# Residual kept whole in SBUF for the final mix, with new carving of the freed weight area, single-count store and load semaphores, and earlier weight squares on the scalar engine

A Trainium2 kernel in raw Bass, reviewed for correctness before it was run.

## The reference

~~~python
import numpy as np
import jax
import jax.numpy as jnp
def _softmax(x, axis=-1):
    return jax.nn.softmax(x, axis=axis)
def _gelu(x):
    return jax.nn.gelu(x, approximate=True)
def _silu(x):
    return jax.nn.silu(x)
def _sigmoid(x):
    return jax.nn.sigmoid(x)
def _layernorm(x, axis=-1, eps=1e-05):
    m = jnp.mean(x, axis=axis, keepdims=True)
    v = jnp.var(x, axis=axis, keepdims=True)
    return (x - m) / jnp.sqrt(v + eps)
def _scatter_add(tgt, idx, src, axis=0):
    return tgt.at[idx].add(src)
def _segment_sum(src, seg, n):
    return jax.ops.segment_sum(src, seg, n)
kernel_name = 'mk_adaln_ffn_d1_seqx_r4_ca6032'
def setup_inputs(seed: int=0):
    np.random.seed(seed)
    _w = jnp.asarray
    def _rec_inputs():
        import jax
        import jax.numpy as jnp
        _rk = jax.random.key(seed)
        x = -0.0003929 + 0.9999 * jax.random.normal(jax.random.fold_in(_rk, 1), (8, 512, 256), jnp.float32)
        _lenS = 512 - jax.random.randint(jax.random.fold_in(_rk, 7), (8,), 0, max(1, 512 // 4) + 1, jnp.int32)
        _lenS2 = 512 - jax.random.randint(jax.random.fold_in(_rk, 8), (8,), 0, max(1, 512 // 4) + 1, jnp.int32)
        cond_256 = -0.0209273 + 1.04763 * jax.random.normal(jax.random.fold_in(_rk, 11), (8, 64), jnp.float32)
        return (x, cond_256)
    x, cond_256 = _rec_inputs()
    def _L0_cond_setup():
        import jax, jax.numpy as jnp
        import numpy as np
        EPS = 1e-08
        def hamilton(q1, q2):
            w1, x1, y1, z1 = (q1[..., i, :] for i in range(4))
            w2, x2, y2, z2 = (q2[..., i, :] for i in range(4))
            w = w1 * w2 - x1 * x2 - y1 * y2 - z1 * z2
            x = w1 * x2 + x1 * w2 + y1 * z2 - z1 * y2
            y = w1 * y2 - x1 * z2 + y1 * w2 + z1 * x2
            z = w1 * z2 + x1 * y2 - y1 * x2 + z1 * w2
            return jnp.stack([w, x, y, z], axis=-2)
        def _normalize(q):
            return q / jnp.sqrt(jnp.sum(q * q, axis=0, keepdims=True) + EPS)
        key = jax.random.key(seed)
        k1, k2, k3, k4 = jax.random.split(key, 4)
        B, T, d_model = (4, 1024, 256)
        quat_dim = d_model // 4
        x = jax.random.normal(k1, (B, T, d_model), dtype=jnp.float32)
        q_left = jax.random.normal(k2, (4, quat_dim), dtype=jnp.float32)
        q_right = jax.random.normal(k3, (4, quat_dim), dtype=jnp.float32)
        spectral_gate = jax.random.uniform(k4, (1, 1, 1, quat_dim), dtype=jnp.float32)
        return {'x': x, 'q_left': q_left, 'q_right': q_right, 'spectral_gate': spectral_gate}
    _L0_cond_all = _L0_cond_setup()
    _L0_cond_in = {k: v for k, v in _L0_cond_all.items() if k in ('q_right', 'spectral_gate')}
    del _L0_cond_all
    def _L0_ffn_setup():
        import jax, jax.numpy as jnp
        import numpy as np
        D_IN, D_H, D_OUT = (256, 256, 256)
        D_MOE = 1024
        N_EXPERTS = 8
        TOP_K = 2
        key = jax.random.key(seed)
        ks = jax.random.split(key, 10)
        s = lambda d: 1.0 / np.sqrt(d)
        x = jax.random.normal(ks[0], (2, 512, D_IN), dtype=jnp.float32)
        W_in = jax.random.normal(ks[1], (D_IN, D_H), dtype=jnp.float32) * s(D_IN)
        b_in = jnp.zeros((D_H,), jnp.float32)
        W_gate = jax.random.normal(ks[2], (D_H, N_EXPERTS), dtype=jnp.float32) * s(D_H)
        b_gate = jnp.zeros((N_EXPERTS,), jnp.float32)
        W1 = jax.random.normal(ks[3], (N_EXPERTS, D_H, D_MOE), dtype=jnp.float32) * s(D_H)
        b1 = jnp.zeros((N_EXPERTS, D_MOE), jnp.float32)
        W2 = jax.random.normal(ks[4], (N_EXPERTS, D_MOE, D_H), dtype=jnp.float32) * s(D_MOE)
        b2 = jnp.zeros((N_EXPERTS, D_H), jnp.float32)
        W_out = jax.random.normal(ks[5], (D_H, D_OUT), dtype=jnp.float32) * s(D_H)
        b_out = jnp.zeros((D_OUT,), jnp.float32)
        return {'x': x, 'W_in': W_in, 'b_in': b_in, 'W_gate': W_gate, 'b_gate': b_gate, 'W1': W1, 'b1': b1, 'W2': W2, 'b2': b2, 'W_out': W_out, 'b_out': b_out}
    _L0_ffn_all = _L0_ffn_setup()
    _L0_ffn_in = {k: v for k, v in _L0_ffn_all.items() if k in ('W_in', 'b_in', 'W_gate', 'b_gate', 'W1', 'b1', 'W2', 'b2', 'W_out', 'b_out')}
    del _L0_ffn_all
    return {'x': x, 'cond_256': cond_256, 'L0_cond_q_right': _L0_cond_in['q_right'], 'L0_cond_spectral_gate': _L0_cond_in['spectral_gate'], 'L0_ffn_W_in': _L0_ffn_in['W_in'], 'L0_ffn_b_in': _L0_ffn_in['b_in'], 'L0_ffn_W_gate': _L0_ffn_in['W_gate'], 'L0_ffn_b_gate': _L0_ffn_in['b_gate'], 'L0_ffn_W1': _L0_ffn_in['W1'], 'L0_ffn_b1': _L0_ffn_in['b1'], 'L0_ffn_W2': _L0_ffn_in['W2'], 'L0_ffn_b2': _L0_ffn_in['b2'], 'L0_ffn_W_out': _L0_ffn_in['W_out'], 'L0_ffn_b_out': _L0_ffn_in['b_out']}
def reference(x, cond_256, L0_cond_q_right, L0_cond_spectral_gate, L0_ffn_W_in, L0_ffn_b_in, L0_ffn_W_gate, L0_ffn_b_gate, L0_ffn_W1, L0_ffn_b1, L0_ffn_W2, L0_ffn_b2, L0_ffn_W_out, L0_ffn_b_out):
    import jax
    import jax.numpy as jnp
    def _L0_cond_ref(x, q_left, q_right, spectral_gate):
        import jax, jax.numpy as jnp
        import numpy as np
        EPS = 1e-08
        def hamilton(q1, q2):
            w1, x1, y1, z1 = (q1[..., i, :] for i in range(4))
            w2, x2, y2, z2 = (q2[..., i, :] for i in range(4))
            w = w1 * w2 - x1 * x2 - y1 * y2 - z1 * z2
            x = w1 * x2 + x1 * w2 + y1 * z2 - z1 * y2
            y = w1 * y2 - x1 * z2 + y1 * w2 + z1 * x2
            z = w1 * z2 + x1 * y2 - y1 * x2 + z1 * w2
            return jnp.stack([w, x, y, z], axis=-2)
        def _normalize(q):
            return q / jnp.sqrt(jnp.sum(q * q, axis=0, keepdims=True) + EPS)
        B, T, d_model = x.shape
        quat_dim = d_model // 4
        x_quat = x.reshape(B, T, 4, quat_dim)
        x_spectral = jnp.fft.fft(x_quat, axis=1)
        x_filtered = jnp.fft.ifft(x_spectral * spectral_gate, axis=1).real.astype(x.dtype)
        q_left_n = _normalize(q_left)
        q_right_n = _normalize(q_right)
        conj_sign = jnp.array([1.0, -1.0, -1.0, -1.0], dtype=x.dtype)[:, None]
        q_right_conj = q_right_n * conj_sign
        x_right = hamilton(x_filtered, q_right_conj)
        x_rotated = hamilton(q_left_n, x_right)
        return x_rotated.reshape(B, T, d_model)
    def _L0_ffn_ref(x, W_in, b_in, W_gate, b_gate, W1, b1, W2, b2, W_out, b_out):
        import jax, jax.numpy as jnp
        import numpy as np
        D_IN, D_H, D_OUT = (256, 256, 256)
        D_MOE = 1024
        N_EXPERTS = 8
        TOP_K = 2
        B, S, _ = x.shape
        h = x @ W_in + b_in
        t = h.reshape(B * S, -1)
        logits = t @ W_gate + b_gate
        probs = jax.nn.softmax(logits, axis=-1)
        topv, topi = jax.lax.top_k(probs, TOP_K)
        topv = topv / jnp.sum(topv, axis=-1, keepdims=True)
        route = jnp.zeros_like(probs).at[jnp.arange(t.shape[0])[:, None], topi].set(topv)
        mid = jax.nn.relu(jnp.einsum('nd,edh->neh', t, W1) + b1)
        eout = jnp.einsum('neh,ehd->ned', mid, W2) + b2
        moe_out = jnp.einsum('ne,ned->nd', route, eout)
        out = moe_out.reshape(B, S, -1) @ W_out + b_out
        return out
    x = x + _L0_ffn_ref(_L0_cond_ref(x, cond_256, L0_cond_q_right, L0_cond_spectral_gate), L0_ffn_W_in, L0_ffn_b_in, L0_ffn_W_gate, L0_ffn_b_gate, L0_ffn_W1, L0_ffn_b1, L0_ffn_W2, L0_ffn_b2, L0_ffn_W_out, L0_ffn_b_out)
    return x
_drawn_inputs = setup_inputs
def setup_inputs(seed=0):
    import zlib
    import numpy as np
    out = dict(_drawn_inputs(seed))
    spreads = {'L0_ffn_b_in': (0.0, 0.1),
     'L0_ffn_b_gate': (0.0, 0.1),
     'L0_ffn_b1': (0.0, 0.1),
     'L0_ffn_b2': (0.0, 0.1),
     'L0_ffn_b_out': (0.0, 0.1)}
    factors = {}
    for name, (base, spread) in spreads.items():
        noise = np.random.default_rng([zlib.crc32(name.encode()), seed]).standard_normal(out[name].shape)
        drawn = base * np.exp(spread * noise) if base else spread * noise
        out[name] = jnp.asarray(drawn.astype(out[name].dtype))
    for name, factor in factors.items():
        out[name] = (out[name] * factor).astype(out[name].dtype)
    return out
~~~

## The kernel before

This version passed the check below.

Parts that the change does not touch are left out, as marked.

~~~python
import concourse.bass as bass
from concourse import mybir
from contextlib import ExitStack
RMAX = bass.bass_isa.ReduceOp.max
def moe_program(nc, x, cond, q_right, gate, W_in, b_in, W_gate, b_gate, W1, b1, W2, b2, W_out, b_out, out):
    f32, f16, i32 = mybir.dt.float32, mybir.dt.float16, mybir.dt.int32
    ALU, ACT, AX = mybir.AluOpType, mybir.ActivationFunctionType, mybir.AxisListType
    P = 128
    N, D = x.shape
    E, _, F = W1.shape
    KD, KF = D // P, F // P
    NT = N // P
    K = 2
    TS = 256
    H = TS // P
    NTILE = (K * N + E * (TS - 1)) // TS
    NA = NTILE * H
    CH = D // 4
    NCOND = cond.shape[0]
    XG = 4
    OB = 8
    zbuf = nc.dram_tensor("z_by_token", (N, D), f32, kind="Internal").ap()
    ybuf = nc.dram_tensor("y_by_choice", (K * N + NTILE * TS, D), f32, kind="Internal").ap()
    ctx = ExitStack()
    with ctx:
        def sb(name, shape, dt):
            return ctx.enter_context(nc.sbuf_tensor(name, shape, dt))
        def sem(name):
            return ctx.enter_context(nc.semaphore(name))
        bank = [ctx.enter_context(nc.psum_tensor(f"bank{i}", [P, 512], f32)) for i in range(8)]
        FB = [bank[i] for i in (0, 1, 6, 7)]
        XB = [bank[i] for i in (2, 3)]
        YB = [bank[i] for i in (4, 5)]
# ... lines 34 to 50 left out
        b2b = sb("b2b", [P, E, D], f32)
        boutb = sb("boutb", [P, D], f32)
        wout = sb("wout", [P, KD, D], f32)
        lq = sb("lq", [P, 4, 4], f32)
# ... lines 55 to 80 left out
        cnti = sb("cnti", [P, 2, E], i32)
        slot = sb("slot", [P, K, NT], f32)
        sloti = sb("sloti", [P, 3, K, NT], i32)
        slotab = sb("slotab", [P, 2, K, NT], f32)
# ... lines 85 to 103 left out
        cbits = sb("cbits", [P, 3, 2, E], i32)
        b1p = sb("b1p", [P, E, KF], f32)
        b1sq = sb("b1sq", [P, E, KF], f32)
        junk = sb("junk", [P, 2048], f16)
        zst = w1s[:, E - 2].bitcast(f32).rearrange("p l k f -> p (l k f)").rearrange("p (s c) -> p s c", s=4)
        zj = w2s[:, E - 2, 0].rearrange("p k d -> p (k d)")[:, 0:2 * D]
        RAW = KD * F
        region = sb("region", [P, 4 * RAW + 2 * XG * D], f32)
        raw1 = region[:, 0:2 * RAW].rearrange("p (s k f) -> p s k f", s=2, k=KD)
        raw2 = region[:, 2 * RAW:4 * RAW].rearrange("p (s k f) -> p s k f", s=2, k=KF)
        xin = region[:, 4 * RAW:4 * RAW + 2 * XG * D].rearrange("p (s t d) -> p s t d", s=2, t=XG)
        gx = region[:, 4 * RAW:4 * RAW + 2 * H * D].rearrange("p (s h d) -> p s h d", s=2, h=H)
        ysb = region[:, 4 * RAW + 2 * H * D:4 * RAW + 4 * H * D].rearrange("p (s h d) -> p s h d", s=2, h=H)
        midf = region[:, 0:KF * TS].rearrange("p (b c) -> p b c", b=4)
        xs = region[:, KF * TS:(KF + 2 * KD) * TS].bitcast(f16).rearrange("p (s l k t) -> p s l k t", s=2, l=2, k=KD)
        mids = region[:, (KF + 2 * KD) * TS:(3 * KF + 2 * KD) * TS].bitcast(f16).rearrange(
            "p (s l b c) -> p s l b c", s=2, l=2, b=4)
        CT = 2
        NS = NT // CT
        SL = 4
        fin = w1s[:].bitcast(f32).rearrange("p e l k f -> p (e l k f)")
        def fin_cut(at, n, pattern, **sizes):
            return fin[:, at * D:(at + n) * D].rearrange(pattern, **sizes)
        yin = fin_cut(0, SL * CT * K, "p (s t k d) -> p s t k d", s=SL, t=CT, k=K)
        xfin = fin_cut(16, SL * CT, "p (s t d) -> p s t d", s=SL, t=CT)
        xb = fin_cut(24, SL * CT, "p (s t d) -> p s t d", s=SL, t=CT)
        osb = fin_cut(32, SL * CT, "p (s t d) -> p s t d", s=SL, t=CT)
        ztok = fin_cut(40, 2 * CT, "p (s t d) -> p s t d", s=2, t=CT)
        y1r = fin_cut(44, 2 * CT, "p (s t d) -> p s t d", s=2, t=CT)
        zt = fin_cut(48, 2 * CT, "p (s t k c) -> p s t k c", s=2, t=CT, k=KD)
        s_q, s_win, s_small, s_late = sem("q_loaded"), sem("win_loaded"), sem("small_loaded"), sem("late_loaded")
        s_x = [sem(f"x_loaded{i}") for i in range(2)]
        s_w1 = [sem(f"w1_loaded{i}") for i in range(2)]
        s_w2 = [sem(f"w2_loaded{i}") for i in range(2)]
        s_const = sem("constants_ready")
        s_pc = sem("pool_chain")
        s_lr = sem("quaternion_tables_ready")
        s_dc = sem("dve_chain")
        s_ac = sem("act_chain")
        s_rep = sem("bias_replicas_ready")
        s_n2 = sem("norm_squares_ready")
        s_root = sem("norm_roots_ready")
        s_rt = sem("rotation_ready")
        s_btp = sem("biases_transposed")
        s_bt = sem("biases_copied")
        s_wep = sem("wefft_product")
        s_we = sem("wefft_copied")
        s_wgp = sem("gate_product")
        s_wg = sem("gate_copied")
        s_xtp = sem("x_transposed")
        s_xt = sem("xt_copied")
        s_zpr, s_zc, s_zsq = sem("z_and_logits_product"), sem("z_copied"), sem("z_squared")
        s_zst = [sem(f"z_stored{i}") for i in range(4)]
# ... lines 157 to 165 left out
        s_xm = sem("z_norm_ready")
        s_xa = sem("z_norm_max_ready")
        s_sq1, s_sq2 = sem("w1_squared"), sem("w2_squared")
        s_sp, s_s = sem("norms_product"), sem("powers_ready")
        s_wh, s_wl = sem("weights_high"), sem("weights_low")
        s_bsq = sem("b1_squared")
        s_tab = sem("tables_ready")
        s_g = [sem(f"rows_gathered{i}") for i in range(2)]
        s_tp = sem("rows_transposed")
        s_xh, s_xl = sem("rows_high"), sem("rows_low")
        s_mp = sem("mid_product")
        s_mf = sem("mid_relu")
        s_mh, s_mq = sem("mid_high"), sem("mid_split")
        s_yp, s_ys = sem("y_product"), sem("y_ready")
        s_sc = [sem(f"rows_scattered{i}") for i in range(2)]
        s_yi = [sem(f"pairs_loaded{i}") for i in range(SL)]
        s_y1 = sem("first_choice_scaled")
        s_z = sem("choices_mixed")
        s_zp = sem("mix_transposed")
        s_zt = sem("mix_copied")
        s_op = sem("out_product")
        s_xb = sem("x_plus_bias")
        s_o = sem("out_ready")
        s_st = [sem(f"out_stored{i}") for i in range(SL)]
        block = ctx.enter_context(nc.Block())
        x_t = x.rearrange("(t p) d -> p t d", p=P)
        out_t = out.rearrange("(t p) d -> p t d", p=P)
        z_t = zbuf.rearrange("(t p) d -> p t d", p=P)
        y_t = ybuf[0:K * N, :].rearrange("(t p k) d -> p t k d", p=P, k=K)
        NG = NT // XG
        NB = NT * K // OB
        def quarter(e, i):
            if i < 2:
                return raw1[:, e % 2, i, :], w1s[:, e, 0, i, :], w1s[:, e, 1, i, :], s12[:, e, 0:1].bitcast(f32)
            k = slice((i - 2) * KF // 2, (i - 1) * KF // 2)
            return tuple(a.rearrange("p k d -> p (k d)") for a in (raw2[:, e % 2, k], w2s[:, e, 0, k], w2s[:, e, 1, k])
                         ) + (s12[:, e, 1:2].bitcast(f32),)
        def later(i, n):
            return not isinstance(i, int) or i >= n
        def tiles(eng, step):
            for a in range(4):
                step(a, a % 2, a // 2)
            with eng.Fori(2, NTILE // 2) as j:
                step(j * 2, 0, j)
                step(j * 2 + 1, 1, j)
            step(NTILE - 1, 0, NTILE // 2)
        def combine(eng, step):
            for i in range(SL):
                step(i, i, 0)
            with eng.Fori(1, NS // SL) as j:
                for q in range(SL):
                    step(j * SL + q, q, j)
        @block.sync
        def _(sp):
            for half in range(2):
                rows = slice(half * CH, (half + 1) * CH)
                with nc.allow_non_contiguous_dma(reason="a few hundred words, one per channel"):
                    sp.dma_start(qsrc[rows, 0:4], q_right.rearrange("c q -> q c")).then_inc(s_q, 16)
# ... lines 224 to 232 left out
            def load_x(g):
                if g >= 2:
                    sp.wait_ge(s_xtp, XG // 2 * (g - 1))
                sp.dma_start(xin[:, g % 2], x_t[:, g * XG:(g + 1) * XG, :]).then_inc(s_x[g % 2], 16)
            def load_w1(e):
                if e >= 2:
# ... lines 239 to 241 left out
            def load_w2(e):
                if e >= 2:
                    sp.wait_ge(s_sq2, e - 1)
                    sp.wait_ge(s_wl, 4 * (e - 1))
                sp.dma_start(raw2[:, e % 2], W2[e].rearrange("(k p) f -> p k f", p=P)).then_inc(s_w2[e % 2], 16)
            load_w2(0)
            load_x(0)
            load_x(1)
            load_w1(1)
            load_w2(1)
            for g in range(2, NG):
                load_x(g)
                if g % 2 == 0:
                    load_w1(g // 2 + 1)
                    load_w2(g // 2 + 1)
            for e in range(NG // 2 + 1, E):
                load_w1(e)
                load_w2(e)
            sp.dma_start(wout[:], W_out.rearrange("(k p) n -> p k n", p=P)).then_inc(s_late, 16)
            sp.dma_start(b2b[:].rearrange("p e d -> p (e d)"),
                         b2.rearrange("e d -> (e d)").partition_broadcast(P)).then_inc(s_late, 16)
            sp.dma_start(boutb[:], b_out.partition_broadcast(P)).then_inc(s_late, 16)
            sp.wait_ge(s_mp, 4 * NTILE)
            for i in range(SL):
                sp.dma_start(xfin[:, i], x_t[:, i * CT:(i + 1) * CT, :]).then_inc(s_yi[i], 16)
            sp.wait_ge(s_sc[0], 16 * H * ((NTILE + 1) // 2))
            sp.wait_ge(s_sc[1], 16 * H * (NTILE // 2))
            def load(i, slot):
                sp.wait_ge(s_z, i - (SL - 1))
                sp.wait_ge(s_xb, i - (SL - 1))
                sp.dma_start(yin[:, slot], y_t[:, bass.ds(i * CT, CT)]).then_inc(s_yi[slot], 16)
                sp.dma_start(xfin[:, slot], x_t[:, bass.ds(i * CT, CT), :]).then_inc(s_yi[slot], 16)
            def store(i, slot):
                sp.wait_ge(s_o, i + 1)
                sp.dma_start(out_t[:, bass.ds(i * CT, CT), :], osb[:, slot]).then_inc(s_st[slot], 16)
            for i in range(SL):
                sp.dma_start(yin[:, i], y_t[:, i * CT:(i + 1) * CT]).then_inc(s_yi[i], 16)
            with sp.Fori(0, NS // SL - 1) as j:
                for q in range(SL):
                    load(j * SL + (q + SL), q)
                    store(j * SL + q, q)
            for i in range(NS - SL, NS):
                store(i, i % SL)
            for slot in range(SL):
                sp.wait_ge(s_st[slot], 16 * (NS // SL))
        @block.gpsimd
        def _(pool):
            chain = [0]
            def link(ins):
                chain[0] += 1
                ins.then_inc(s_pc, 1)
                pool.wait_ge(s_pc, chain[0])
            g = nc.gpsimd
            link(g.memset(ident[:], 0.0))
            g.affine_select(out=ident[:], in_=ident[:], compare_op=ALU.not_equal, fill=1.0, base=0,
                            pattern=[[-1, P]], channel_multiplier=1)
            link(g.memset(mask[:], 0.0))
            link(g.affine_select(out=mask[:], in_=mask[:], compare_op=ALU.not_equal, fill=1.0, base=0,
                                 pattern=[[-1, CH]], channel_multiplier=1))
            link(g.affine_select(out=mask[:], in_=mask[:], compare_op=ALU.not_equal, fill=1.0, base=-CH,
                                 pattern=[[-1, CH]], channel_multiplier=1))
            link(g.memset(before[:], 0.0))
            link(g.affine_select(out=before[:], in_=before[:], compare_op=ALU.is_ge, fill=1.0, base=0,
                                 pattern=[[-1, P]], channel_multiplier=1))
            g.memset(ones[:], 1.0)
            g.memset(ones16[:], 1.0)
            g.iota(iota_row[:], [[1, P]], base=0, channel_multiplier=0, allow_small_or_imprecise_dtypes=True)
            g.iota(iota_e[:], [[1, E]], base=-E, channel_multiplier=0, allow_small_or_imprecise_dtypes=True)
# ... lines 310 to 317 left out
            for i in range(NT // 2):
                pool.wait_ge(s_zc, i + 1)
                pool.dma_start(z_t[:, 2 * i:2 * i + 2, :], zst[:, i % 4].rearrange("p (t d) -> p t d", t=2)
                               ).then_inc(s_zst[i % 4], 16)
            pool.wait_ge(s_xm, 1)
            g.partition_all_reduce(xmax[:, 1:2], xmax[:, 0:1], P, RMAX).then_inc(s_xa, 1)
            for b in range(NB):
                pool.wait_ge(s_ohe, b + 1)
                if b >= 2:
                    pool.wait_ge(s_ohp, b - 1)
                k, t = divmod(b * OB, NT)
                for part in range(2):
                    last = g.tensor_tensor(oha[:, b % 2, :, part, :], ohc[:, b % 2],
                                           choice_id[:, part, k, t:t + OB].unsqueeze(2).to_broadcast([P, OB, NA]),
                                           ALU.mult)
                last.then_inc(s_oh, 1)
            def gather(a):
                for h in range(H):
                    at = src[:, 1, a * H + h:a * H + h + 1]
                    g.indirect_dma_start(out=gx[:, a % 2, h, :], out_offset=None, in_=zbuf,
                                         in_offset=bass.IndirectOffsetOnAxis(ap=at, axis=0)).then_inc(s_g[a % 2], 16)
            def scatter(a):
                pool.wait_ge(s_ys, a + 1)
                for h in range(H):
                    at = dst[:, a * H + h:a * H + h + 1]
                    g.indirect_dma_start(out=ybuf, out_offset=bass.IndirectOffsetOnAxis(ap=at, axis=0),
                                         in_=ysb[:, a % 2, h, :], in_offset=None).then_inc(s_sc[a % 2], 16)
            pool.wait_ge(s_idx, 1)
            for q in range(4):
                pool.wait_ge(s_zst[q], 16 * (NT // 8))
            gather(0)
            gather(1)
            for a in range(NTILE):
                if a + 2 < NTILE:
                    pool.wait_ge(s_tp, a + 1)
                    gather(a + 2)
                if a:
                    scatter(a - 1)
            scatter(NTILE - 1)
            def add_bias(i, slot, j):
                pool.wait_ge(s_yi[slot], (j + 1) * 32)
                if later(i, SL):
                    pool.wait_ge(s_o, i - (SL - 1))
                g.tensor_tensor(xb[:, slot], xfin[:, slot], boutb[:].unsqueeze(1).to_broadcast([P, CT, D]),
                                ALU.add).then_inc(s_xb, 1)
            combine(pool, add_bias)
        @block.scalar
        def _(act):
            s = nc.scalar
            act.wait_ge(s_n2, 1)
            s.activation(nrm[:, 1, :], nrm[:, 0, :], ACT.Sqrt).then_inc(s_root, 1)
            def z_squares(i):
                act.wait_ge(s_zc, i + 1)
                if i:
                    act.wait_ge(s_zsq, i)
                s.activation(zj[:], zst[:, i % 4], ACT.Square, accum_out=xss[:, i:i + 1]).then_inc(s_zsq, 1)
            def w1_squares(e):
                act.wait_ge(s_w1[e % 2], 16 * (e // 2 + 1))
                if e:
                    act.wait_ge(s_sq2, e)
                s.activation(junk[:], raw1[:, e % 2].rearrange("p k f -> p (k f)"), ACT.Square,
                             accum_out=wss[:, e, 0:1]).then_inc(s_sq1, 1)
            def w2_squares(e):
                act.wait_ge(s_w2[e % 2], 16 * (e // 2 + 1))
                act.wait_ge(s_sq1, e + 1)
                s.activation(junk[:], raw2[:, e % 2].rearrange("p k f -> p (k f)"), ACT.Square,
                             accum_out=wss[:, e, 1:2]).then_inc(s_sq2, 1)
            def piece(e, i):
                if i == 0:
                    act.wait_ge(s_s, e + 1)
                    if e == E - 2:
                        for q in range(4):
                            act.wait_ge(s_zst[q], 16 * (NT // 8))
                raw, high, _, scale = quarter(e, i)
                s.activation(high, raw, ACT.Copy, scale=scale).then_inc(s_wh, 1)
                if i == 2 and e + 1 < E:
                    w1_squares(e + 1)
                if i == 3 and e + 1 < E:
                    w2_squares(e + 1)
            w1_squares(0)
            w2_squares(0)
            for i in range(4):
                piece(0, i)
            for i in range(NT // 2):
                piece(1 + i // 4, i % 4)
                if i:
                    z_squares(i - 1)
            z_squares(NT // 2 - 1)
            piece(5, 0)
            act.wait_ge(s_ml, 1)
            s.activation(lg[:], t3[:], ACT.Exp).then_inc(s_exp, 1)
            for e in range(5, E):
                for i in range(1 if e == 5 else 0, 4):
                    if e == E - 1 and i == 0:
                        act.wait_ge(s_ohp, NB)
                    piece(e, i)
            act.wait_ge(s_tab, 1)
            act.wait_ge(s_wl, 4 * (E - 1) + 2)
            def rows_high(a, par):
                act.wait_ge(s_tp, a + 1)
                s.activation(xs[:, par, 0].rearrange("p k t -> p (k t)"), XB[par][:], ACT.Copy,
                             scale=sx[:, 0:1].bitcast(f32)).then_inc(s_xh, 1)
            def tile(a, par, j):
                e = act.value_load(tile_e[0:1, bass.ds(a, 1)], min_val=0, max_val=E - 1)
                for b in range(4):
                    act.wait_ge(s_mp, a * 4 + (b + 1))
                    if later(a, 1):
                        act.wait_ge(s_mq, a * 4 + (b - 3))
                    for c in range(2):
                        m = s.activation(midf[:, b, c * TS:(c + 1) * TS], FB[b][:, c * TS:(c + 1) * TS], ACT.Relu,
                                         bias=b1p[:, bass.ds(e, 1), 2 * b + c:2 * b + c + 1].rearrange("p e c -> p (e c)"),
                                         scale=cbits[:, 0, 1, bass.ds(e, 1)].bitcast(f32))
                    m.then_inc(s_mf, 1)
                if not isinstance(a, int) or a < NTILE - 1:
                    rows_high(a + 1, 1 - par)
            rows_high(0, 0)
            tiles(act, tile)
            def copy_mix(i, par):
                act.wait_ge(s_zp, i + 1)
                if later(i, 2):
                    act.wait_ge(s_op, i - 1)
                s.activation(zt[:, par].rearrange("p t k c -> p (t k c)"), bank[par][:], ACT.Copy).then_inc(s_zt, 1)
            def scale_first(i, slot, j):
                act.wait_ge(s_yi[slot], (j + 1) * 32)
                if later(i, 2):
                    act.wait_ge(s_z, i - 1)
                for t in range(CT):
                    m = s.activation(y1r[:, slot % 2, t, :], yin[:, slot, t, 0, :], ACT.Copy,
                                     scale=route[:, 0, bass.ds(i * CT + t, 1)])
                m.then_inc(s_y1, 1)
                if later(i, 1):
                    copy_mix(i - 1, (slot + 1) % 2)
            combine(act, scale_first)
            copy_mix(NS - 1, (NS - 1) % 2)
        @block.vector
        def _(dve):
            v = nc.vector
            chain = [0]
            def link(ins):
                chain[0] += 1
                ins.then_inc(s_dc, 1)
                dve.wait_ge(s_dc, chain[0])
            def bc(ap, shape):
                return ap.to_broadcast(shape)
            dve.wait_ge(s_q, 16 * 6)
            link(v.tensor_tensor(qsq[:, 0:4 + NCOND], qsrc[:, 0:4 + NCOND], qsrc[:, 0:4 + NCOND], ALU.mult))
            v.tensor_reduce(nrm[:, 2, 0:1], qsq[:, 0:4], AX.X, ALU.add)
            link(v.tensor_reduce(nrm[:, 2, 1:2], qsq[:, 4:4 + NCOND], AX.X, ALU.add))
            v.tensor_scalar(nrm[:, 0, :], nrm[:, 2, :], 1e-8, None, ALU.add).then_inc(s_n2, 1)
            LQ = [[0, -1, -2, -3], [1, 0, -3, 2], [2, 3, 0, -1], [3, -2, 1, 0]]
            RQ = [[0, 1, 2, 3], [-1, 0, -3, 2], [-2, 3, 0, -1], [-3, -2, 1, 0]]
            for table, first, signs in ((lq, 4, LQ), (rq, 0, RQ)):
                for i in range(4):
                    for j in range(4):
                        q = signs[i][j]
                        last = v.tensor_scalar(table[:, i, j:j + 1], qsrc[:, first + abs(q):first + abs(q) + 1],
                                               -1.0 if q < 0 else 1.0, None, ALU.mult)
            last.then_inc(s_lr, 1)
            dve.wait_ge(s_lr, 1)
            for m in range(4):
                to = coef if m == 0 else ctmp
                link(v.tensor_tensor(to[:], bc(lq[:, :, m:m + 1], [P, 4, 4]), bc(rq[:, m:m + 1, :], [P, 4, 4]),
                                     ALU.mult))
# ... lines 481 to 492 left out
            for half in range(2):
                rows = slice(half * CH, (half + 1) * CH)
                for k in range(KD):
                    last = v.tensor_tensor(rt[rows, k, :].rearrange("p (i c) -> p i c", i=4),
                                           bc(mask[rows, :].unsqueeze(1), [CH, 4, CH]),
                                           bc(coef[rows, 2 * k + half, :].unsqueeze(2), [CH, 4, CH]), ALU.mult)
            last.then_inc(s_rt, 1)
            dve.wait_ge(s_btp, 1)
            v.tensor_copy(bT[:], bank[7][:, 0:E * KF + KD]).then_inc(s_bt, 1)
            dve.wait_ge(s_bt, 1)
            v.tensor_copy(binrep[:], bc(bT[:, E * KF:E * KF + KD].unsqueeze(2), [P, KD, P])).then_inc(s_rep, 1)
            def x_pair(i):
                dve.wait_ge(s_xtp, i + 1)
# ... lines 506 to 508 left out
            def z_pair(i):
# ... lines 510 to 513 left out
                v.tensor_tensor(zst[:, i % 4].rearrange("p (t d) -> p t d", t=2),
                                bank[i % 2][:].rearrange("p (t d) -> p t d", t=2),
                                bc(binb[:].unsqueeze(1), [P, 2, D]), ALU.add).then_inc(s_zc, 1)
            def powers(e):
                dve.wait_ge(s_sp, e + 1)
# ... lines 519 to 555 left out
            def wide(i):
                return bc(mx[:, i, :].unsqueeze(2), T3)
            def ie():
                return bc(iota_e[:].unsqueeze(1), T3)
            dve.wait_ge(s_zsq, NT // 2)
            v.tensor_reduce(xmax[:, 0:1], xss[:], AX.X, ALU.max).then_inc(s_xm, 1)
            dve.wait_ge(s_zpr, NT // 2)
            dve.wait_ge(s_wg, 1)
            link(v.tensor_tensor(lg[:], bank[6][:, 0:NT * E].rearrange("p (t e) -> p t e", t=NT),
                                 bc(bg[:].unsqueeze(1), T3), ALU.add))
            link(v.tensor_reduce(col(0), lg[:], AX.X, ALU.max))
            v.tensor_tensor(t3[:], lg[:], wide(0), ALU.subtract).then_inc(s_ml, 1)
# ... lines 568 to 597 left out
            link(v.tensor_tensor(sv[:], sv[:], rk[:, 0], ALU.add))
            link(v.tensor_tensor(sv[:], sv[:], bc(cnt[:, 3, :].unsqueeze(2), [P, E, NT]), ALU.add))
            for k in range(K):
                link(v.tensor_tensor(t3[:], oh[:, k], sv[:].rearrange("p e t -> p t e"), ALU.mult))
                link(v.tensor_reduce(slot[:, k, :], t3[:], AX.X, ALU.add))
            piece(5, 2)
            link(v.tensor_copy(sloti[:, 0], slot[:]))
            link(v.tensor_scalar(sloti[:, 1], sloti[:, 0], P.bit_length() - 1, None, ALU.logical_shift_right))
            link(v.tensor_scalar(sloti[:, 2], sloti[:, 0], P - 1, None, ALU.bitwise_and))
# ... lines 607 to 609 left out
            for b in range(NB):
                k, t = divmod(b * OB, NT)
                if b >= 2:
                    dve.wait_ge(s_oh, b - 1)
                    dve.wait_ge(s_ohp, b - 1)
                v.tensor_tensor(ohc[:, b % 2], iota_row[:, 0:NA].unsqueeze(1).to_broadcast([P, OB, NA]),
                                slotab[:, 0, k, t:t + OB].unsqueeze(2).to_broadcast([P, OB, NA]),
                                ALU.is_equal).then_inc(s_ohe, 1)
                v.tensor_tensor(ohb[:, b % 2], iota_row[:].unsqueeze(1).to_broadcast([P, OB, P]),
                                slotab[:, 1, k, t:t + OB].unsqueeze(2).to_broadcast([P, OB, P]),
                                ALU.is_equal).then_inc(s_ohu, 1)
                if b % 2:
# ... lines 622 to 644 left out
            v.tensor_tensor(b1p[:], bT[:, 0:E * KF].rearrange("p (e c) -> p e c", e=E),
                            bc(cbits[:, 2, 1, :].bitcast(f32).unsqueeze(2), [P, E, KF]),
                            ALU.mult).then_inc(s_tab, 1)
            link(v.tensor_tensor(te[:, 0], bc(iota_row[0:1, 0:NTILE].unsqueeze(2), [1, NTILE, E]),
                                 bc(cnt[0:1, 1, :].unsqueeze(1), [1, NTILE, E]), ALU.is_ge))
            link(v.tensor_reduce(te[:, 1, :, 0], te[:, 0], AX.X, ALU.add))
            link(v.tensor_scalar(tile_e[:], te[:, 1, :, 0], float(E - 1), None, ALU.min))
# ... lines 652 to 666 left out
            def y_out(a, par, before):
                e = dve.value_load(tile_e[0:1, bass.ds(a, 1)], min_val=0, max_val=E - 1)
                dve.wait_ge(s_yp, a + 1)
                if later(a, 2):
                    dve.wait_ge(s_sc[par], before * (16 * H))
                for h in range(H):
                    last = v.scalar_tensor_tensor(ysb[:, par, h, :], YB[par][:, h * D:(h + 1) * D],
                                                  cbits[:, 1, 1, bass.ds(e, 1)].bitcast(f32),
                                                  b2b[:, bass.ds(e, 1), :].rearrange("p e d -> p (e d)"),
                                                  ALU.mult, ALU.add)
                last.then_inc(s_ys, 1)
            def tile(a, par, j):
                for b in range(4):
                    dve.wait_ge(s_mf, a * 4 + (b + 1))
                    v.tensor_copy(mids[:, par, 0, b, :], midf[:, b, :]).then_inc(s_mh, 1)
                    dve.wait_ge(s_mh, a * 4 + (b + 1))
                    v.tensor_tensor(mids[:, par, 1, b, :], midf[:, b, :], mids[:, par, 0, b, :],
                                    ALU.subtract).then_inc(s_mq, 1)
                if not isinstance(a, int) or a < NTILE - 1:
                    rows_low(a + 1, 1 - par)
                if later(a, 1):
                    y_out(a - 1, 1 - par, j if par else j - 1)
            rows_low(0, 0)
            tiles(dve, tile)
            y_out(NTILE - 1, 0, NTILE // 2)
            def finish(i, slot, j):
                dve.wait_ge(s_op, i + 1)
                dve.wait_ge(s_xb, i + 1)
                if later(i, SL):
                    dve.wait_ge(s_st[slot], j * 16)
                v.tensor_tensor(osb[:, slot].rearrange("p t d -> p (t d)"), bank[2 + slot % 2][:],
                                xb[:, slot].rearrange("p t d -> p (t d)"), ALU.add).then_inc(s_o, 1)
            def mix(i, slot, j):
                dve.wait_ge(s_yi[slot], (j + 1) * 32)
                dve.wait_ge(s_y1, i + 1)
                if later(i, 2):
                    dve.wait_ge(s_zp, i - 1)
                for t in range(CT):
                    last = v.scalar_tensor_tensor(ztok[:, slot % 2, t, :], yin[:, slot, t, 1, :],
                                                  route[:, 1, bass.ds(i * CT + t, 1)], y1r[:, slot % 2, t, :],
                                                  ALU.mult, ALU.add)
                last.then_inc(s_z, 1)
                if later(i, 2):
                    finish(i - 2, (slot - 2) % SL, j if slot >= 2 else j - 1)
            combine(dve, mix)
            finish(NS - 2, SL - 2, NS // SL - 1)
            finish(NS - 1, SL - 1, NS // SL - 1)
        @block.tensor
        def _(pe):
            mm, tr = nc.tensor.matmul, nc.tensor.transpose
            NR = E * KF + KD
            pe.wait_ge(s_const, 1)
            pe.wait_ge(s_small, 16 * 4)
            tr(bank[7][:, 0:NR], brow[:], ident[0:NR, 0:NR]).then_inc(s_btp, 1)
            def x_pair(i):
                g = 2 * i // XG
                pe.wait_ge(s_x[g % 2], 16 * (g // 2 + 1))
                if i >= 2:
                    pe.wait_ge(s_xt, i - 1)
                for t in range(2):
                    for k in range(KD):
                        last = tr(bank[4 + i % 2][:, (t * KD + k) * P:(t * KD + k + 1) * P],
                                  xin[:, g % 2, (2 * i + t) % XG, k * P:(k + 1) * P], ident[:])
                last.then_inc(s_xtp, 1)
            def norms(e):
                pe.wait_ge(s_sq2, e + 1)
                if e:
                    pe.wait_ge(s_s, e)
                mm(bank[2][:, 2 * e:2 * e + 2], ones[:], wss[:, e], start=True, stop=True).then_inc(s_sp, 1)
            def z_pair(i):
# ... lines 737 to 786 left out
            for b in range(NB):
                pe.wait_ge(s_oh, b + 1)
                pe.wait_ge(s_ohu, b + 1)
                for q in range(OB):
                    last = mm(bank[7][:, 0:2 * NA], ohb[:, b % 2, q, :],
                              oha[:, b % 2, q].rearrange("p a c -> p (a c)"),
                              start=(b == 0 and q == 0), stop=(b == NB - 1 and q == OB - 1))
                last.then_inc(s_ohp, 1)
                if b == NB - 3:
                    norms(7)
            def rows_t(a, par, j):
                pe.wait_ge(s_g[par], (j + 1) * (16 * H))
                if later(a, 2):
                    pe.wait_ge(s_xl, a - 1)
                for k in range(KD):
# ... lines 802 to 805 left out
            def w1_at(e, l, k, c):
                return w1s[:, bass.ds(e, 1), l, k, c * P:(c + 1) * P].rearrange("p e f -> p (e f)")
            def w2_at(e, l, c):
                return w2s[:, bass.ds(e, 1), l, c, :].rearrange("p e f -> p (e f)")
            def first_layer(a, par, e):
                pe.wait_ge(s_xl, a + 1)
                for b in range(4):
                    if later(a, 1):
                        pe.wait_ge(s_mf, a * 4 + (b - 3))
                    for c in range(2):
# ... lines 816 to 823 left out
            def second_layer(a, par, e):
                if later(a, 2):
                    pe.wait_ge(s_ys, a - 1)
                for b in range(4):
                    pe.wait_ge(s_mq, a * 4 + (b + 1))
                    for c in range(2):
                        f = 2 * b + c
                        for l, w in ((0, 0), (1, 0), (0, 1)):
                            for h in range(H):
                                last = mm(YB[par][:, h * D:(h + 1) * D],
                                          mids[:, par, l, b, c * TS + h * P:c * TS + (h + 1) * P], w2_at(e, w, f),
                                          start=(f == 0 and l == 0 and w == 0 and h == 0),
                                          stop=(f == KF - 1 and w == 1), skip_group_check=True)
                last.then_inc(s_yp, 1)
            def expert(a):
                return pe.value_load(tile_e[0:1, bass.ds(a, 1)], min_val=0, max_val=E - 1)
            def tile(a, par, j):
                first_layer(a, par, expert(a))
                if not isinstance(a, int) or a < NTILE - 1:
                    rows_t(a + 1, 1 - par, j + par)
                if later(a, 1):
                    second_layer(a - 1, 1 - par, expert(a - 1))
            rows_t(0, 0, 0)
# ... lines 847 to 850 left out
            def project(i, par):
                pe.wait_ge(s_zt, i + 1)
                if later(i, 2):
                    pe.wait_ge(s_o, i - 1)
                for t in range(CT):
                    for k in range(KD):
                        last = mm(bank[2 + par][:, t * D:(t + 1) * D], zt[:, par, t, k, :], wout[:, k, :],
                                  start=(k == 0), stop=(k == KD - 1))
                last.then_inc(s_op, 1)
            def mix_t(i, slot, j):
                pe.wait_ge(s_z, i + 1)
                if later(i, 2):
                    pe.wait_ge(s_zt, i - 1)
                for t in range(CT):
                    for k in range(KD):
                        last = tr(bank[slot % 2][:, (t * KD + k) * P:(t * KD + k + 1) * P],
                                  ztok[:, slot % 2, t, k * P:(k + 1) * P], ident[:])
                last.then_inc(s_zp, 1)
                if later(i, 1):
                    project(i - 1, (slot + 1) % 2)
            combine(pe, mix_t)
            project(NS - 1, (NS - 1) % 2)
_ARGS = ['x', 'cond_256', 'L0_cond_q_right', 'L0_cond_spectral_gate', 'L0_ffn_W_in', 'L0_ffn_b_in', 'L0_ffn_W_gate',
         'L0_ffn_b_gate', 'L0_ffn_W1', 'L0_ffn_b1', 'L0_ffn_W2', 'L0_ffn_b2', 'L0_ffn_W_out', 'L0_ffn_b_out']
def kernel(**inputs):
# ... lines 876 to 881 left out
    for name in _ARGS:
# ... lines 883 to 888 left out
        args.append(nc.dram_tensor(f"in_{name}", a.shape, _mybir.dt.from_np(a.dtype), kind="ExternalInput").ap())
    shape = _np.shape(inputs['x'])
    out = nc.dram_tensor("out_0", (shape[0] * shape[1], shape[2]), _mybir.dt.float32, kind="ExternalOutput").ap()
# ... lines 892 to 895 left out
~~~

## The change

The final phase used to stream the residual `x` through four slots, add the bias into a second buffer and build the output in a third. The new version loads all of `x` into `xall` as soon as the first-layer products are finished. GpSimd adds `b_out` in place, VectorE adds the projection in place, and stores leave straight from `xall`, so slot hand-backs and several semaphores disappear. On ScalarE, the squares of the next expert's weights move one quarter earlier, so that its norms and scales are ready sooner.

~~~diff
--- before.py
+++ after.py
@@ -123,15 +123,13 @@
         SL = 4
         fin = w1s[:].bitcast(f32).rearrange("p e l k f -> p (e l k f)")
         def fin_cut(at, n, pattern, **sizes):
             return fin[:, at * D:(at + n) * D].rearrange(pattern, **sizes)
-        yin = fin_cut(0, SL * CT * K, "p (s t k d) -> p s t k d", s=SL, t=CT, k=K)
-        xfin = fin_cut(16, SL * CT, "p (s t d) -> p s t d", s=SL, t=CT)
-        xb = fin_cut(24, SL * CT, "p (s t d) -> p s t d", s=SL, t=CT)
-        osb = fin_cut(32, SL * CT, "p (s t d) -> p s t d", s=SL, t=CT)
-        ztok = fin_cut(40, 2 * CT, "p (s t d) -> p s t d", s=2, t=CT)
-        y1r = fin_cut(44, 2 * CT, "p (s t d) -> p s t d", s=2, t=CT)
-        zt = fin_cut(48, 2 * CT, "p (s t k c) -> p s t k c", s=2, t=CT, k=KD)
+        xall = fin_cut(0, NT, "p (t d) -> p t d", t=NT)
+        yin = fin_cut(NT, SL * CT * K, "p (s t k d) -> p s t k d", s=SL, t=CT, k=K)
+        ztok, y1r = (fin_cut(NT + SL * CT * K + i * 2 * CT, 2 * CT, "p (s t d) -> p s t d", s=2, t=CT)
+                     for i in range(2))
+        zt = fin_cut(NT + SL * CT * K + 4 * CT, 2 * CT, "p (s t k c) -> p s t k c", s=2, t=CT, k=KD)
         s_q, s_win, s_small, s_late = sem("q_loaded"), sem("win_loaded"), sem("small_loaded"), sem("late_loaded")
         s_x = [sem(f"x_loaded{i}") for i in range(2)]
         s_w1 = [sem(f"w1_loaded{i}") for i in range(2)]
         s_w2 = [sem(f"w2_loaded{i}") for i in range(2)]
@@ -185,9 +183,10 @@
         s_zt = sem("mix_copied")
         s_op = sem("out_product")
         s_xb = sem("x_plus_bias")
         s_o = sem("out_ready")
-        s_st = [sem(f"out_stored{i}") for i in range(SL)]
+        s_xf = sem("residual_loaded")
+        s_st = sem("out_stored")
         block = ctx.enter_context(nc.Block())
         x_t = x.rearrange("(t p) d -> p t d", p=P)
         out_t = out.rearrange("(t p) d -> p t d", p=P)
         z_t = zbuf.rearrange("(t p) d -> p t d", p=P)
@@ -261,30 +260,28 @@
             sp.dma_start(b2b[:].rearrange("p e d -> p (e d)"),
                          b2.rearrange("e d -> (e d)").partition_broadcast(P)).then_inc(s_late, 16)
             sp.dma_start(boutb[:], b_out.partition_broadcast(P)).then_inc(s_late, 16)
             sp.wait_ge(s_mp, 4 * NTILE)
-            for i in range(SL):
-                sp.dma_start(xfin[:, i], x_t[:, i * CT:(i + 1) * CT, :]).then_inc(s_yi[i], 16)
+            for c in range(4):
+                t = slice(c * NT // 4, (c + 1) * NT // 4)
+                sp.dma_start(xall[:, t], x_t[:, t, :]).then_inc(s_xf, 16)
             sp.wait_ge(s_sc[0], 16 * H * ((NTILE + 1) // 2))
             sp.wait_ge(s_sc[1], 16 * H * (NTILE // 2))
             def load(i, slot):
                 sp.wait_ge(s_z, i - (SL - 1))
-                sp.wait_ge(s_xb, i - (SL - 1))
                 sp.dma_start(yin[:, slot], y_t[:, bass.ds(i * CT, CT)]).then_inc(s_yi[slot], 16)
-                sp.dma_start(xfin[:, slot], x_t[:, bass.ds(i * CT, CT), :]).then_inc(s_yi[slot], 16)
-            def store(i, slot):
+            def store(i):
                 sp.wait_ge(s_o, i + 1)
-                sp.dma_start(out_t[:, bass.ds(i * CT, CT), :], osb[:, slot]).then_inc(s_st[slot], 16)
+                sp.dma_start(out_t[:, bass.ds(i * CT, CT), :], xall[:, bass.ds(i * CT, CT)]).then_inc(s_st, 16)
             for i in range(SL):
                 sp.dma_start(yin[:, i], y_t[:, i * CT:(i + 1) * CT]).then_inc(s_yi[i], 16)
             with sp.Fori(0, NS // SL - 1) as j:
                 for q in range(SL):
                     load(j * SL + (q + SL), q)
-                    store(j * SL + q, q)
+                    store(j * SL + q)
             for i in range(NS - SL, NS):
-                store(i, i % SL)
-            for slot in range(SL):
-                sp.wait_ge(s_st[slot], 16 * (NS // SL))
+                store(i)
+            sp.wait_ge(s_st, 16 * NS)
         @block.gpsimd
         def _(pool):
             chain = [0]
             def link(ins):
@@ -354,13 +351,12 @@
                 if a:
                     scatter(a - 1)
             scatter(NTILE - 1)
             def add_bias(i, slot, j):
-                pool.wait_ge(s_yi[slot], (j + 1) * 32)
-                if later(i, SL):
-                    pool.wait_ge(s_o, i - (SL - 1))
-                g.tensor_tensor(xb[:, slot], xfin[:, slot], boutb[:].unsqueeze(1).to_broadcast([P, CT, D]),
+                t = bass.ds(i * CT, CT)
+                g.tensor_tensor(xall[:, t], xall[:, t], boutb[:].unsqueeze(1).to_broadcast([P, CT, D]),
                                 ALU.add).then_inc(s_xb, 1)
+            pool.wait_ge(s_xf, 16 * 4)
             combine(pool, add_bias)
         @block.scalar
         def _(act):
             s = nc.scalar
@@ -389,11 +385,11 @@
                         for q in range(4):
                             act.wait_ge(s_zst[q], 16 * (NT // 8))
                 raw, high, _, scale = quarter(e, i)
                 s.activation(high, raw, ACT.Copy, scale=scale).then_inc(s_wh, 1)
+                if i == 1 and e + 1 < E:
+                    w1_squares(e + 1)
                 if i == 2 and e + 1 < E:
-                    w1_squares(e + 1)
-                if i == 3 and e + 1 < E:
                     w2_squares(e + 1)
             w1_squares(0)
             w2_squares(0)
             for i in range(4):
@@ -437,9 +433,9 @@
                 if later(i, 2):
                     act.wait_ge(s_op, i - 1)
                 s.activation(zt[:, par].rearrange("p t k c -> p (t k c)"), bank[par][:], ACT.Copy).then_inc(s_zt, 1)
             def scale_first(i, slot, j):
-                act.wait_ge(s_yi[slot], (j + 1) * 32)
+                act.wait_ge(s_yi[slot], (j + 1) * 16)
                 if later(i, 2):
                     act.wait_ge(s_z, i - 1)
                 for t in range(CT):
                     m = s.activation(y1r[:, slot % 2, t, :], yin[:, slot, t, 0, :], ACT.Copy,
@@ -688,17 +684,16 @@
                     y_out(a - 1, 1 - par, j if par else j - 1)
             rows_low(0, 0)
             tiles(dve, tile)
             y_out(NTILE - 1, 0, NTILE // 2)
-            def finish(i, slot, j):
+            def finish(i, par):
                 dve.wait_ge(s_op, i + 1)
                 dve.wait_ge(s_xb, i + 1)
-                if later(i, SL):
-                    dve.wait_ge(s_st[slot], j * 16)
-                v.tensor_tensor(osb[:, slot].rearrange("p t d -> p (t d)"), bank[2 + slot % 2][:],
-                                xb[:, slot].rearrange("p t d -> p (t d)"), ALU.add).then_inc(s_o, 1)
+                t = bass.ds(i * CT, CT)
+                v.tensor_tensor(xall[:, t], bank[2 + par][:].rearrange("p (t d) -> p t d", t=CT), xall[:, t],
+                                ALU.add).then_inc(s_o, 1)
             def mix(i, slot, j):
-                dve.wait_ge(s_yi[slot], (j + 1) * 32)
+                dve.wait_ge(s_yi[slot], (j + 1) * 16)
                 dve.wait_ge(s_y1, i + 1)
                 if later(i, 2):
                     dve.wait_ge(s_zp, i - 1)
                 for t in range(CT):
@@ -706,12 +701,12 @@
                                                   route[:, 1, bass.ds(i * CT + t, 1)], y1r[:, slot % 2, t, :],
                                                   ALU.mult, ALU.add)
                 last.then_inc(s_z, 1)
                 if later(i, 2):
-                    finish(i - 2, (slot - 2) % SL, j if slot >= 2 else j - 1)
+                    finish(i - 2, slot % 2)
             combine(dve, mix)
-            finish(NS - 2, SL - 2, NS // SL - 1)
-            finish(NS - 1, SL - 1, NS // SL - 1)
+            finish(NS - 2, 0)
+            finish(NS - 1, 1)
         @block.tensor
         def _(pe):
             mm, tr = nc.tensor.matmul, nc.tensor.transpose
             NR = E * KF + KD
~~~

## The check

The check is the build for the chip, then a run in the instruction-level simulator with its race detector on. The run must end, and the outputs must be finite and agree with the reference within bounds. The ways it can end:

A. it passes
B. a data race: two accesses to the same memory (SBUF, PSUM or DRAM) that nothing orders, a PSUM bank conflict among them
C. a semaphore race: a wait that different increments can meet, or an increment or clear that is not ordered with a wait and can change what the wait sees
D. deadlock or hang: instructions wait on each other for ever, whether the build finds the cycle, the simulator stops, or the run times out
E. NaN or inf turns up in an output or on the way
F. wrong values: finite, but they differ from the reference by more than the check allows
G. a read of memory that was never written or still holds another tile's data, or an access out of bounds
H. the build refuses the kernel: no space, an operand or instruction that the hardware rules do not allow, or a check of the builder such as low-precision accumulation
I. the chip stops the program with an error

## The review, before the run

Sizes: N=4096, D=256, NT=32, E=8, NTILE=39, CT=2, NS=16, SL=4, NB=8.

**Carving of `fin`.** One expert of `w1s` is 2048 fp32, or 8 units of D, so `fin` has 64 units. `xall` takes 0–32, `yin` 32–48, `ztok` 48–52, `y1r` 52–56 and `zt` 56–60. Nothing overlaps and all of it fits.

**Reuse of `w1s`.** The `xall` loads follow `sp.wait_ge(s_mp, 4 * NTILE)`, which covers the last first-layer matmul, the last reader of `w1s`. ScalarE and VectorE reach `y1r` and `ztok` only after `s_yi`. Those loads come later in SP order, so the old `zst` area under them is also free. `zt` follows through `s_zp`.

**`xall` chain.**
- Four loads raise `s_xf` to 64, and GpSimd waits for `16 * 4`. Only the full total meets that wait, so sharing one semaphore is sound.
- `add_bias(i)` writes tiles 2i and 2i+1 and raises `s_xb`.
- `finish` waits `dve.wait_ge(s_xb, i + 1)`, updates the same tiles and raises `s_o`.
- `store(i)` waits `s_o >= i + 1`. No later write touches those tiles, so dropping the old `s_st` wait in `finish` is right.
- Each step owns its two tiles, so GpSimd running ahead does no harm.

**`boutb`.** GpSimd no longer waits on `s_yi`, but it passed `s_ys >= 39` in `scatter`. `y_out` needs `b2b`, whose load shares `s_late` with `boutb`. A sound wait there must take the full 48. That wait lies in omitted lines.

**`yin`.** There is now one DMA per slot and round, with waits at `(j + 1) * 16`. The reload waits `s_z >= i - 3`. `mix` waits for `s_y1` first, so both readers of the slot are done and no later increment can meet an earlier wait.

**Stores.** 4·3 in the loop plus 4 after it make 16, and `16 * NS` is 256. Only the complete total meets the wait.

**Banks 2 and 3.** `project(i)` uses `2 + i % 2`. `finish(i - 2, slot % 2)` has the same parity, and the tail calls use 0 and 1. PE still waits `s_o >= i - 1` before reuse. The bank view is [128, 2, 256], matching `xall[:, t]`.

**SP progress.** `store(k)` needs `finish(k)`, which VectorE runs in step k+2. The load for k+2 was issued two SP steps earlier or in the opening four, so no cycle appears.

**Earlier squares.** This is the deadlock suspicion.
- At z-loop index 4m+1, ScalarE now waits for W1 of expert m+2. SP issues that load after `load_x(2m+2)`, which needs x pairs through 4m+1 transposed.
- ScalarE has finished `z_squares` through 4m−1. The four `zst` slots alone would let VectorE advance through z pair 4m+3.
- High pieces through (m+1, 1) exist, enough for VectorE to supply the copies PE needs.
- At index 4m+2 the W2 load needs `s_wl >= 4(m+1)`, which is the low pieces of experts up to m. Their high parts are long done.
- Expert 7's loads need low pieces and squares of expert 5, and nothing later. `norms(7)` needs `w2_squares(7)`, which now follows `piece(6, 2)` and precedes the `s_ohp` wait.
- The `junk` writes still alternate through `s_sq1` and `s_sq2`. Each square runs once, since expert 5 resumes at i=1.

**Dynamic addresses.** `bass.ds(i * CT, CT)` now selects SBUF operands on GpSimd, a VectorE output and a DMA source, all through an fp32 view of fp16 storage. Indices run from 4 to 26 in the `finish` loop and 0 to 22 in the store loop, inside 32. Dynamic reads and dynamic DRAM stores already worked.

**Numerics.** The sum is still projection plus (x plus bias), in fp32. All of `xall` is loaded before it is read.

**Least trust.** The dynamic SBUF operands on the bitcast view come first, then the VectorE and PE interleaving in omitted lines, on which the squares argument leans.

Chances: A 0.86, B 0.04, C 0.01, D 0.03, E 0.005, F 0.02, G 0.01, H 0.02, I 0.005.

Forecast: A.

## The result

The version passed the check.

## Why

The only runs shown are the version before and this one, and both passed. No run with a part left out is shown, so the slips below are reasoned and not run.

**`xall` in place of `xfin`, `xb` and `osb`.** Each pair of tiles has one writer at a time.
- The four loads raise `s_xf` by 16 each, and GpSimd starts behind `pool.wait_ge(s_xf, 16 * 4)`.
- The in-place bias add raises `s_xb`, and `finish` waits `dve.wait_ge(s_xb, i + 1)`.
- `finish` raises `s_o`, and the store waits `sp.wait_ge(s_o, i + 1)`.

Nothing writes those tiles again. The removed waits on `s_o` in `add_bias`, on `s_xb` in `load` and on `s_st` in `finish` guarded slots that no longer exist. Waiting 16 per load on the shared `s_xf` would have been a slip. The Trainium skill's page "DMA: Bandwidth & Descriptors" says that a partial count can be met by another transfer's early engine completions.

**Landing on `w1s`.** `xall` fills units 0–32 of `fin`, `yin` 32–48, `ztok` 48–52, `y1r` 52–56 and `zt` 56–60, out of 64. The first load stands behind `sp.wait_ge(s_mp, 4 * NTILE)`, which is 156, the end of the first-layer products. Moving these loads above that wait would let them overwrite weights still to be read.

**`s_yi` halved on every side.** Each slot now gets one increment of 16 per round, and both remaining waiters ask for `(j + 1) * 16`. Suppose `mix` had kept 32. In code order its wait on `s_yi[0]` precedes its increment of `s_z`. On SP, `load(4, 0)` waits for `s_z` to reach 1 before the second increment of `s_yi[0]`. `mix(0)` and that load would then wait for each other for ever.

**Yin reuse.** `load(i, slot)` waits for `s_z` at `i - 3`, so `mix(i - 4)` is done. `mix` itself waited `s_y1`, so ScalarE's read of the slot is done too.

**Banks and totals.** `finish(i - 2, slot % 2)` reads the bank that `project` filled, since both parities equal that of `i`. PE refills it only after `pe.wait_ge(s_o, i - 1)`. Stores number 12 in the loop and 4 after it, which meets `16 * NS` = 256 exactly.

**Squares one quarter earlier.** The `junk` order is unchanged: `w1_squares(e)` waits for `s_sq2` at `e`, and `w2_squares(e)` for `s_sq1` at `e + 1`. At the end, PE's `norms(7)` waits for `s_sq2` at 8. ScalarE reaches `w2_squares(7)` after `piece(6, 2)`, ahead of its own wait on `s_ohp` in the last expert. Placed after that wait, the square would close a cycle: ScalarE would wait for all of PE's batches, and PE would be held at `norms(7)` for the square.

In the z loop, the earlier square waits on loads that depend on PE's transposes, and these depend on VectorE's order. Much of that order stands in lines left out. The run that ended decides it: the semaphores shown only rise and the waits shown are all lower bounds, so a cycle among them would not depend on timing.

**Not settled.** The `s_late` wait that covers `boutb` is left out. GpSimd still passes `s_ys` at 39 in `scatter` first, as in the version before, and the passing run found no race there. How much error margin remains, and whether the change saves time, is not shown.

## On a chip

The pass leaves speed open: GpSimd's bias add and VectorE's work share an SBUF port pair by the SBUF skill page, and no timing is shown. By the same page, a start address held in a register escapes the alignment check; by the code, the dynamic `xall` offsets are multiples of 512 fp32 words, so they keep the alignment of the view's start. Nothing shown tells whether the result on a chip agrees within the bounds.

## The review in hindsight

The forecast was right. The deciding step was to give each pair of tiles in `xall` its own chain, from `s_xf` through `s_xb` and `s_o` to the store, and to see that no later write comes back to it. That showed the removed waits to be unneeded and not merely dropped. The count of `s_yi` against the new 16 closed the other likely fault.

The squares argument has a small flaw. "SP issues that load after `load_x(2m+2)`" does not hold for m=3, because `NG` is 8 and there is no `load_x(8)`. The load for expert 5 follows `load_x(7)`, which asks `s_xtp` for only 12, so the real condition is weaker and the conclusion stands.

The claim about expert 7's loads is also wider than the text supports: only the waits of `load_w2` are printed, and those of `load_w1` are left out. The review did name that area as resting on omitted lines.

## What to carry to other kernels

When a streamed buffer becomes one whole resident buffer, list each wait that is removed and name the reuse or the arrival it guarded; it must stay unless that need is gone or something else that orders the two accesses, such as another wait or an explicit drain, meets it. When a slot loses one of its transfers, change the count at every waiter, and check that no waiter's count needs the increment of a reload that itself stands behind that waiter. Let several transfers in flight share a semaphore only if the wait asks for their full total. When work moves earlier on one engine, trace each new blocking point to its producers and check that none of them needs something later on that same engine.
